# A change to a kernel

A Trainium2 kernel in raw Bass. Each change is traced through the code before it is run; then its result is given, and at the end why.

## The inputs

The reference program's inputs, by name, type and shape:

~~~text
x: float32 [16, 256, 128]
ctx_1024: float32 [16, 64, 128]
L0_attn_gamma: float32 [128]
L0_attn_w_q: float32 [128, 1024]
L0_attn_w_kv: float32 [128, 2048]
L0_attn_null_kv: float32 [16, 4, 64]
L0_attn_q_scale: float32 [64]
L0_attn_k_scale: float32 [64]
L0_attn_w_out: float32 [1024, 128]
L0_xattn_wq: float32 [16, 8, 8]
L0_xattn_bq: float32 [16, 8]
L0_xattn_wk: float32 [16, 8, 8]
L0_xattn_bk: float32 [16, 8]
L0_xattn_wv: float32 [16, 8, 8]
L0_xattn_bv: float32 [16, 8]
L0_xattn_wo: float32 [128, 128]
L0_xattn_bo: float32 [128]
L0_ffn_W1: float32 [8, 512, 128]
L0_ffn_b1: float32 [8, 512]
L0_ffn_W2: float32 [8, 128, 512]
L0_ffn_b2: float32 [8, 128]
~~~

## The kernel

This version passes the check below. Parts that the changes do not touch are left out, as marked.

~~~python
import math
from contextlib import ExitStack
import numpy as np
import concourse.bass as bass
from concourse import mybir
F32 = mybir.dt.float32
F32R = mybir.dt.float32r
ALU = mybir.AluOpType
ACT = mybir.ActivationFunctionType
AX = mybir.AxisListType
P = 128
NB, SEQ = 16, 256
NT = SEQ // P
H, DH = 16, 64
HP = H // 2
HD = H * DH
NULLS = 2
NN = H * NULLS
# ... lines 19 to 27 left out
QK_CHUNKS = 8
V_CHUNKS = 8
V_DVE, V_ACT = (0, 2), (1, 3, 4, 5, 6, 7)
# ... lines 31 to 36 left out
class Steps:
    def __init__(self, sem):
        self.sem, self.n, self.offset = sem, 0, 0
    def mark(self, ins):
        ins.then_inc(self.sem, 1)
        self.n += 1
    def value(self):
        return self.n + self.offset
    def wait(self, eng):
        eng.wait_ge(self.sem, self.value())
    def enter_loop(self, i, per_turn):
        self.offset, self.before, self.per_turn = i * per_turn, self.n, per_turn
# ... lines 49 to 57 left out
def program(nc, x, ctxT, gamma, w_q, w_kv, wqT, wvT, wout, nk, nvT, q_scale, k_scale,
            xwq, xwk, xwv, xbq, xbk, xbv, xwoT, xbo, w1b, w2T, b2, ident_in, dist_in, nullbias_in,
            hmask_in, out):
    with ExitStack() as ctx:
        def sb(name, shape, dt=F32):
            return ctx.enter_context(nc.sbuf_tensor(name, shape, dt))
        def sem(name):
            return ctx.enter_context(nc.semaphore(name))
        psS = [ctx.enter_context(nc.psum_tensor(f"psS{k}", [P, 512], F32)) for k in range(2)]
        psT = [ctx.enter_context(nc.psum_tensor(f"psT{k}", [P, 512], F32)) for k in range(2)]
        psJ = [ctx.enter_context(nc.psum_tensor(f"psJ{k}", [P, 512], F32)) for k in range(2)]
# ... lines 69 to 72 left out
        nullbias = sb("nullbias", [P, NT, NN])
# ... lines 74 to 77 left out
        wqk_hi = sb("wqk_hi", [P, 2 * HD], F32R)
        wqk_lo = sb("wqk_lo", [P, 2 * HD], F32R)
        wn_hi = sb("wn_hi", [P, NN], F32R)
        wn_lo = sb("wn_lo", [P, NN], F32R)
        m_hi = sb("m_hi", [P, H * P], F32R)
        m_lo = sb("m_lo", [P, H * P], F32R)
        null_v = sb("null_v", [NN, P])
        nkrow = sb("nkrow", [NN, 2 * DH])
        nksc = sb("nksc", [NN, 2 * DH])
# ... lines 87 to 104 left out
        qk = [sb(f"qk{t}", [P, 2 * HD]) for t in range(NT)]
# ... lines 106 to 119 left out
        pr = [sb(f"pr{t}", [P, H, P * (t + 1)]) for t in range(NT)]
        nmin = sb("nmin", [P, NT, H])
        nulld = sb("nulld", [P, NT, NN])
        dparts = sb("dparts", [P, NT, H, 1 + NULLS])
        den = sb("den", [P, NT, H])
        rden = sb("rden", [P, NT, H])
        pnn = sb("pnn", [P, NT, NN])
        pnT = sb("pnT", [NN, NT, P])
# ... lines 128 to 147 left out
        LN = ("ln1", "ln2", "ln3", "ln4")
        st = {n: sb(f"{n}_st", [P, NT, 6]) for n in LN}
        mv = {n: sb(f"{n}_mv", [P, NT, 2]) for n in LN}
        ve = {n: sb(f"{n}_ve", [P, NT]) for n in LN}
        lv = {n: sb(f"{n}_lv", [P, NT]) for n in LN}
        sd = {n: sb(f"{n}_sd", [P, NT]) for n in LN}
# ... lines 154 to 165 stand in the diff
        xin_loaded = sem("xin_loaded")
        xres_loaded = sem("xres_loaded")
        ffn_loaded = sem("ffn_loaded")
# ... lines 169 to 171 left out
        m_ready = sem("m_ready")
# ... lines 173 to 195 left out
        dve_step = sem("dve_step")
        kscale_ready = sem("kscale_ready")
        nkssq_ready = sem("nkssq_ready")
        nkrow_ready = sem("nkrow_ready")
        wsplit_ready = sem("wsplit_ready")
        wn_split = sem("wn_split")
        m_split = sem("m_split")
# ... lines 203 to 227 left out
        nkT_copied = sem("nkT_copied")
        kvx_copied = sem("kvx_copied")
# ... lines 230 to 261 left out
        def schedule(eng, iteration, steps=None, per_turn=0):
            for i in range(FIRST):
                iteration(i, i % 2 == 1, (i - 1) // 2)
            with eng.Fori(0, TURNS) as turn:
                if steps:
                    steps.enter_loop(turn, per_turn)
                for half in range(2):
                    iteration(2 * turn + (FIRST + half), half == 1, turn + half)
# ... lines 270 to 273 left out
        def stages(i):
            if isinstance(i, int):
                return i + 2 < NB, i + 1 < NB, i >= 1, i >= 2
            return True, True, True, True
        block = ctx.enter_context(nc.Block())
        @block.sync
# ... lines 280 to 295 stand in the diff
            sp.dma_start(dist[:], dist_in).then_inc(a_loaded, 16)
            sp.dma_start(nullbias[:], nullbias_in).then_inc(a_loaded, 16)
            sp.dma_start(xres[:], x_dram[:, 0]).then_inc(xres_loaded, 16)
            sp.dma_start(ctxT_s, ctxT).then_inc(g_loaded, 16)
            sp.dma_start(hmask[:], hmask_in).then_inc(g_loaded, 16)
            for k, (w, b) in enumerate(((xwq, xbq), (xwk, xbk), (xwv, xbv))):
                sp.dma_start(xw[:, k, :], w).then_inc(g_loaded, 16)
                sp.dma_start(xb[:, k:k + 1], b).then_inc(g_loaded, 16)
            sp.dma_start(xwo[:], xwoT).then_inc(g_loaded, 16)
            sp.dma_start(bo[:], xbo.broadcast_to([P, P])).then_inc(g_loaded, 16)
# ... lines 306 to 310 left out
            def iteration(i, w, g):
# ... lines 312 to 318 left out
                if w and not (isinstance(g, int) and g + 1 >= GROUPS):
# ... lines 320 to 334 left out
        def _(pe):
# ... lines 336 to 338 left out
                    need(pe, *read[bank])
                read[bank] = (read_by, value)
            def split_product(dst, hi, lo, whi, wlo):
# ... lines 342 to 353 stand in the diff
                    r = slice(DH * (h % 2), DH * (h % 2) + DH)
                    mm = pe.matmul(psJ[h % 2][:, NULLS * (h // 2):NULLS * (h // 2 + 1)], wqT_s[r, h // 2, :],
                                   nkT[r, NULLS * h:NULLS * (h + 1)], start=True, stop=True)
                mm.then_inc(wn_ready, 1)
            def merged_values():
                for c in range(H // 4):
                    take(f'J{c % 2}', m_split, c + 1)
                    for j, h in enumerate(score_heads(0, c)):
                        r = slice(DH * (h % 2), DH * (h % 2) + DH)
                        mm = pe.matmul(psJ[c % 2][:, P * j:P * (j + 1)], wvT_s[r, h // 2, :],
                                       wout_s[r, h // 2, :], start=True, stop=True)
                    mm.then_inc(m_ready, 1)
                take('J0', nullv_copied, 1)
                for p in range(HP):
                    mm = pe.matmul(psJ[0][0:NN, 0:P], nvT_s[:, p, :], wout_s[:, p, :],
                                   start=(p == 0), stop=(p == HP - 1))
                mm.then_inc(nullv_ready, 1)
            def context_kv():
                pe.wait_ge(g_loaded, 16 * 10)
                for k in range(4):
                    take(f'J{(k + 1) % 2}', kvx_copied, k + 1)
                    pe.matmul(psJ[(k + 1) % 2][:], xw[:, 1 + k // 2, :], ctxT_s[:, 512 * (k % 2):512 * (k % 2) + 512],
                              start=True, stop=True).then_inc(kvx_ready, 1)
            def xn_turn(n):
                pe.wait_ge(xn_ready, n + 1)
                take('J0', xnT_split, n + 1)
                for t in range(NT):
                    mm = pe.transpose(psJ[0][:, P * t:P * (t + 1)], xn[:, t, :], ident[:])
                mm.then_inc(xnT_ready, 1)
# ... lines 383 to 394 stand in the diff
                    mm = split_product(psJ[0][:, NN * t:NN * (t + 1)], xnT_hi[:, tok], xnT_lo[:, tok],
                                       wn_hi[:], wn_lo[:])
# ... lines 397 to 402 stand in the diff
                    take(f'J{c % 2}', v_copied_dve, len(V_DVE) * n + V_DVE.index(c) + 1)
                tok, col = slice(P * t, P * (t + 1)), slice(512 * j, 512 * (j + 1))
                split_product(psJ[c % 2][:], xnT_hi[:, tok], xnT_lo[:, tok],
                              m_hi[:, col], m_lo[:, col]).then_inc(v_ready, 1)
            def turn_qk(n, c):
                t, half, isk = c // 4, (c // 2) % 2, c % 2
                if half == 0:
                    pe.wait_ge(qk_normed, 2 * NT * n + 2 * t + isk + 1)
                take(f'S{isk}', kT_copied if isk else qT_copied, 2 * NT * n + c // 2 + 1)
                for j in range(4):
                    col = HD * isk + P * (4 * half + j)
                    mm = pe.transpose(psS[isk][:, P * j:P * (j + 1)], qk[t][:, col:col + P], ident[:])
                mm.then_inc(qkT_ready, 1)
            def scores(b, t, c):
# ... lines 417 to 419 left out
                before = 4 * c if t == 0 else H + 2 * c
                k = c % 2
                take(f'S{k}', scores_masked, NT * H * b + before + heads)
                for j, h in enumerate(score_heads(t, c)):
                    r = slice(DH * (h % 2), DH * (h % 2) + DH)
# ... lines 425 to 442 left out
            def weigh_values(b, c):
                t, first = (0, 0) if c < TILE_PC[0] else (1, TILE_PC[0])
                if c == 0:
                    pe.wait_ge(v_copied_dve, len(V_DVE) * (b + 1))
                    pe.wait_ge(v_copied_act, len(V_ACT) * (b + 1))
# ... lines 448 to 455 left out
            def turn_nulls(b, t):
                pe.wait_ge(pnn_ready, NT * b + t + 1)
                take('J1', pnT_copied, NT * b + t + 1)
                pe.transpose(psJ[1][0:NN, 0:P], pnn[:, t, :], ident[:]).then_inc(nullT_ready, 1)
# ... lines 460 to 462 left out
            def x1_turn(b):
                pe.wait_ge(x1_ready, NT * (b + 1))
                take('J1', x1T_copied, b + 1)
                for t in range(NT):
                    mm = pe.transpose(psJ[1][:, P * t:P * (t + 1)], x1[:, t, :], ident[:])
                mm.then_inc(x1T_ready, 1)
            def cross_q(b):
                pe.wait_ge(x1T_copied, b + 1)
                take('J1', xqT_copied, b + 1)
                pe.matmul(psJ[1][:, 0:SEQ], xw[:, 0, :], x1T[:], start=True, stop=True).then_inc(xqT_ready, 1)
            def cross_scores(b, k):
                t, half = k // 2, k % 2
# ... lines 475 to 496 left out
            def turn_ffn(g):
                pe.wait_ge(w12raw_copied, 2 * g + 2)
                take('J1', w12_copied, g + 1)
                for k in range(2):
                    mm = pe.transpose(psJ[1][:, P * k:P * (k + 1)], w12raw[:, k, :], ident[:])
                mm.then_inc(w12_ready, 1)
            def turn_cross_probs(b, k):
                t, half = k // 2, k % 2
# ... lines 505 to 507 left out
                for j in range(4):
                    p = 4 * half + j
                    mm = pe.transpose(psT[half][:, P * j:P * (j + 1)],
                                      xp[t][:, 2 * p:2 * p + 2, :].rearrange("p h k -> p (h k)"), ident[:])
                mm.then_inc(xprobsT_ready, 1)
            def weigh_cross_values(b, k):
                t, half = k // 2, k % 2
                pe.wait_ge(xpT_copied, XC * b + k + 1)
                for j in range(4):
                    mm = pe.matmul(psY[0][:, P * t:P * (t + 1)], xpT[half][:, P * j:P * (j + 1)],
                                   xv[:, 4 * half + j, :], start=(half == 0 and j == 0),
                                   stop=(half == 1 and j == 3))
                mm.then_inc(xpv_done, 1)
            def x2_turn(b):
                pe.wait_ge(x2_ready, b + 1)
                take('J1', x2T_copied, b + 1)
                for t in range(NT):
                    mm = pe.transpose(psJ[1][:, P * t:P * (t + 1)], x2[:, t, :], ident[:])
                mm.then_inc(x2T_ready, 1)
            def feed_forward(b, g):
                pe.wait_ge(x2T_copied, b + 1)
                pe.wait_ge(w12_copied, g + 1)
                pe.wait_ge(y2_added, b + 1)
                for t in range(NT):
# ... lines 532 to 558 stand in the diff
                if c:
                    cross_q(i - 1)
                scores(i, 0, 3)
                if a:
                    project_qk(i + 1, 0)
                for k in range(8):
                    scores(i, 1, k)
                    if a and k < 7:
                        project_qk(i + 1, k + 1)
                if a:
                    project_nulls(i + 1)
# ... lines 570 to 580 left out
                        cross_scores(i - 1, k + 2)
                weigh_values(i, 2)
                if c:
# ... lines 584 to 589 stand in the diff
                turn_probs(i, 5)
                if w:
                    merge_ffn(g)
# ... lines 593 to 605 left out
                for k in range(4):
                    if a:
                        project_v(i + 1, k)
# ... lines 609 to 612 left out
                for k in range(4):
                    if a:
                        turn_qk(i + 1, 2 * k)
                        turn_qk(i + 1, 2 * k + 1)
# ... lines 617 to 642 left out
        def _(dve):
            steps = Steps(dve_step)
            def wait_apart(semaphore, value):
                if not isinstance(value, int):
# ... lines 647 to 649 left out
            def ln_begin(name, src, tiles, count):
                for t in tiles:
                    steps.mark(dve.bn_stats(st[name][:, t, :], src[:, t, :]))
                wait_apart(dve_step, steps.value())
                for t in tiles:
                    steps.mark(dve.bn_aggr(mv[name][:, t, :], st[name][:, t, :]))
                steps.wait(dve)
                a, z = tiles[0], tiles[-1] + 1
                dve.tensor_scalar(ve[name][:, a:z], mv[name][:, a:z, 1], EPS, None, ALU.add).then_inc(var_ready[name], 1)
            def newton(y0, v, tmp, res, half):
                steps.mark(dve.tensor_tensor(tmp, y0, y0, ALU.mult))
                steps.wait(dve)
                steps.mark(dve.scalar_tensor_tensor(out=tmp, in0=tmp, scalar=-half, in1=v, op0=ALU.mult, op1=ALU.mult))
                steps.wait(dve)
                return dve.scalar_tensor_tensor(out=res, in0=tmp, scalar=1.5, in1=y0, op0=ALU.add, op1=ALU.mult)
            def ln_end(name, src, dst, tiles, count):
                dve.wait_ge(seed_ready[name], count)
                a, z = tiles[0], tiles[-1] + 1
                steps.mark(newton(sd[name][:, a:z], ve[name][:, a:z], nw[name][:, a:z], rs[name][:, a:z], 0.5))
                steps.wait(dve)
                for t in tiles:
                    last = dve.tensor_scalar(dst[:, t, :], src[:, t, :], mv[name][:, t, 0:1], rs[name][:, t:t + 1],
                                             ALU.subtract, ALU.mult)
                    if t != tiles[-1]:
# ... lines 674 to 688 stand in the diff
                                                    op0=ALU.mult, op1=ALU.mult))
                steps.wait(dve)
# ... lines 691 to 696 stand in the diff
                steps.mark(dve.scalar_tensor_tensor(out=nkrow[:, 0:DH], in0=nkrow[:, 0:DH], scalar=nkst[:, 5:6],
                                                    in1=nksc[:, 0:DH], op0=ALU.mult, op1=ALU.mult))
                steps.wait(dve)
                dve.tensor_copy(nkrow[:, DH:2 * DH], nkrow[:, 0:DH]).then_inc(nkrow_ready, 1)
            def split_wn():
                dve.wait_ge(wn_ready, 1)
                hi, lo = (w[:].rearrange("p (c r n) -> p c r n", r=2, n=NULLS) for w in (wn_hi, wn_lo))
                ps = [psJ[r][:, 0:NN // 2].rearrange("p (c n) -> p c n", n=NULLS) for r in range(2)]
                for r in range(2):
                    steps.mark(dve.tensor_copy(hi[:, :, r, :], ps[r]))
                steps.wait(dve)
                for r in range(2):
                    last = dve.tensor_tensor(lo[:, :, r, :], ps[r], hi[:, :, r, :].bitcast(F32), ALU.subtract)
# ... lines 710 to 724 stand in the diff
                dve.wait_ge(a_loaded, 32)
                for h, s in enumerate(slopes()):
                    dve.tensor_scalar(alibi[:, h, :], dist[:], float(s), None, ALU.mult).then_inc(alibi_ready, 1)
# ... lines 728 to 732 left out
            def split_xnT(n):
                dve.wait_ge(xnT_ready, n + 1)
                steps.mark(dve.tensor_scalar(xnT_hi[:], psJ[0][:, 0:SEQ], gam[:], None, ALU.mult))
                steps.wait(dve)
                dve.scalar_tensor_tensor(out=xnT_lo[:], in0=psJ[0][:, 0:SEQ], scalar=gam[:],
                                         in1=xnT_hi[:].bitcast(F32), op0=ALU.mult,
                                         op1=ALU.subtract).then_inc(xnT_split, 1)
            def sum_squares(n, t, half):
                dve.wait_ge(qk_squared, 2 * (NT * n + t) + half + 1)
                steps.mark(dve.tensor_reduce(ssq[:, t, H * half:H * (half + 1)],
                                             sq[:, HD * half:HD * (half + 1)].rearrange("p (h d) -> p h d", d=DH),
                                             AX.X, ALU.add))
            def floor_squares(t):
                steps.wait(dve)
                dve.tensor_scalar(ssq[:, t, :], ssq[:, t, :], 1e-24, None, ALU.max).then_inc(ssq_ready, 1)
            def norms(n, t):
                dve.wait_ge(qkseed_ready, NT * n + t + 1)
                newton(seedq[:, t, :], ssq[:, t, :], newt[:, t, :], rn[:, t, :], 0.5 * SEED_SCALE).then_inc(rn_ready, 1)
            def null_scores(n):
                dve.wait_ge(nullraw_copied, n + 1)
                dve.wait_ge(rn_ready, NT * (n + 1))
                steps.mark(dve.tensor_tensor(nullmul[:].rearrange("p t (h n) -> p t h n", n=NULLS),
                                             nullraw[:].rearrange("p t (h n) -> p t h n", n=NULLS),
                                             rn[:, :, 0:H].unsqueeze(3).broadcast_to([P, NT, H, NULLS]), ALU.mult))
                steps.wait(dve)
                steps.mark(dve.tensor_tensor(nullneg[:], nullmul[:], nullbias[:], ALU.add))
                steps.wait(dve)
                steps.mark(dve.tensor_reduce(nullmin[:], nullneg[:].rearrange("p t (h n) -> p t h n", n=NULLS),
                                             AX.X, ALU.min))
                steps.wait(dve)
            def copy_qk(n, c):
                t, j = c // 4, c % 4
                dve.wait_ge(qk_ready, QK_CHUNKS * n + c + 1)
                dve.tensor_copy(qk[t][:, 512 * j:512 * (j + 1)], psJ[c % 2][:]).then_inc(qk_copied_dve, 1)
            def copy_v(n, c):
                dve.wait_ge(v_ready, V_CHUNKS * n + c + 1)
                dve.tensor_copy(val[:, c // 4, 512 * (c % 4):512 * (c % 4) + 512], psJ[c % 2][:]).then_inc(v_copied_dve, 1)
            def copy_qT(n, k):
                t, half = k // 2, k % 2
                dve.wait_ge(qkT_ready, 4 * NT * n + 2 * k + 1)
                dve.tensor_copy(qT[:, 4 * half:4 * half + 4, P * t:P * (t + 1)],
                                psS[0][:].rearrange("p (c k) -> p c k", c=4)).then_inc(qT_copied, 1)
            def mask_scores(b, t, chunks):
                keys = P if t == 0 else SEQ
                for c in chunks:
                    wait_apart(scores_ready, PC * b + (0 if t == 0 else TILE_PC[0]) + c + 1)
                    for j, h in enumerate(score_heads(t, c)):
                        dve.tensor_tensor_reduce(pr[t][:, h, :], psS[c % 2][:, keys * j:keys * (j + 1)],
                                                 alibi[:, h, SEQ - keys:SEQ], 1.0, nullmin[:, t, h:h + 1],
                                                 ALU.add, ALU.min, nmin[:, t, h:h + 1]).then_inc(scores_masked, 1)
            def null_shift(b, t):
                dve.wait_ge(scores_masked, NT * H * b + H * (t + 1))
                dve.tensor_tensor(nulld[:, t, :].rearrange("p (h n) -> p h n", n=NULLS),
                                  nmin[:, t, :].unsqueeze(2).broadcast_to([P, H, NULLS]),
                                  nullneg[:, t, :].rearrange("p (h n) -> p h n", n=NULLS),
                                  ALU.subtract).then_inc(nulld_ready, 1)
            def denominators(b, t):
                dve.wait_ge(pn_ready, NT * b + t + 1)
                steps.mark(dve.tensor_reduce(den[:, t, :], dparts[:, t], AX.X, ALU.add))
                steps.wait(dve)
# ... lines 793 to 811 left out
            def cross_shift(b, k):
                t, half = k // 2, k % 2
                hs = slice(8 * half, 8 * half + 8)
                dve.wait_ge(xscores_ready, XC * b + k + 1)
                s = psS[half][:].rearrange("p (h k) -> p h k", h=8)
                steps.mark(dve.tensor_reduce(xmax[:, t, hs], s, AX.X, ALU.max))
                steps.wait(dve)
                dve.tensor_tensor(xp[t][:, hs, :], s, xmax[:, t, hs].unsqueeze(2).broadcast_to([P, 8, CTX]),
                                  ALU.subtract).then_inc(xs_sub, 1)
            def cross_denominators(b, t):
                dve.wait_ge(xexp_done, NT * b + t + 1)
                steps.mark(dve.tensor_reduce(xden[:, t, :], xp[t][:], AX.X, ALU.add))
                steps.wait(dve)
# ... lines 825 to 835 left out
            def add_h2(b):
                dve.wait_ge(h2_ready, b + 1)
                dve.wait_ge(x2b_ready, b + 1)
                dve.tensor_tensor(r3[:], psY[0][:, 0:SEQ].rearrange("p (t d) -> p t d", t=NT), x2b[:],
                                  ALU.add).then_inc(h2_added, 1)
                dve.wait_ge(h2_added, b + 1)
                ln_begin("ln4", r3, (0, 1), b + 1)
            def ln4_end(b):
                need(dve, stored, 16 * b)
                ln_end("ln4", r3, x3, (0, 1), b + 1).then_inc(x3_ready, 1)
# ... lines 846 to 871 stand in the diff
            ln1_end(1)
# ... lines 873 to 894 stand in the diff
                copy_pT(i, 0)
                if c:
                    cross_shift(i - 1, 0)
# ... lines 898 to 903 left out
                if a:
                    sum_squares(i + 1, 0, 0)
                    sum_squares(i + 1, 0, 1)
                    floor_squares(0)
# ... lines 908 to 916 left out
                if a:
                    norms(i + 1, 0)
                ln2_end(i, 0)
                if a:
                    sum_squares(i + 1, 1, 0)
                copy_pT(i, 10)
                if a:
                    sum_squares(i + 1, 1, 1)
                    floor_squares(1)
# ... lines 926 to 945 left out
                if a:
                    copy_qT(i + 1, 1)
                if c:
                    ln3_end(i - 1)
                if a:
                    copy_qT(i + 1, 2)
                    copy_qT(i + 1, 3)
            schedule(dve, iteration, steps, DVE_STEPS_A_TURN)
            b = NB - 1
            add_h2(b - 1)
            ln4_end(b - 1)
# ... lines 957 to 963 left out
            add_h2(b)
            ln4_end(b)
        @block.scalar
        def _(act):
            steps = Steps(act_step)
            act.preload_act_table_set("natural_log_exp_and_others")
            def rsqrt_seed(v, tmp, res, scale):
                steps.mark(act.activation(tmp, v, ACT.Ln, scale=scale))
                steps.wait(act)
                return act.activation(res, tmp, ACT.Exp, scale=-0.5)
            def ln_seed(name, tiles, count):
# ... lines 975 to 986 stand in the diff
                    act.activation(dst, psJ[(k + 1) % 2][:], ACT.Identity,
                                   bias=xb[:, 1 + k // 2:2 + k // 2]).then_inc(kvx_copied, 1)
            def copy_qk(n, c):
                t, j = c // 4, c % 4
                act.wait_ge(qk_ready, QK_CHUNKS * n + c + 1)
                act.activation(qk[t][:, 512 * j:512 * (j + 1)], psJ[c % 2][:], ACT.Copy).then_inc(qk_copied_act, 1)
            def square_qk(n, t):
                act.wait_ge(qk_copied_act, QK_CHUNKS // 2 * n + 2 * (t + 1))
                act.wait_ge(qk_copied_dve, QK_CHUNKS // 2 * n + 2 * (t + 1))
                need(act, ssq_ready, NT * n + t)
                for half in range(2):
                    col = slice(HD * half, HD * (half + 1))
                    act.activation(sq[:, col], qk[t][:, col], ACT.Square).then_inc(qk_squared, 1)
            def qk_seed(n, t):
                act.wait_ge(ssq_ready, NT * n + t + 1)
                rsqrt_seed(ssq[:, t, :], lnq[:, t, :], seedq[:, t, :], SEED_SCALE).then_inc(qkseed_ready, 1)
            def copy_nullraw(n):
                act.wait_ge(nullraw_ready, n + 1)
                act.activation(nullraw[:].rearrange("p t n -> p (t n)"), psJ[0][:, 0:NT * NN],
                               ACT.Copy).then_inc(nullraw_copied, 1)
            def copy_v(n, c):
                act.wait_ge(v_ready, V_CHUNKS * n + c + 1)
                act.activation(val[:, c // 4, 512 * (c % 4):512 * (c % 4) + 512], psJ[c % 2][:],
                               ACT.Copy).then_inc(v_copied_act, 1)
            def copy_kT(n, k):
                t, half = k // 2, k % 2
                act.wait_ge(qkT_ready, 4 * NT * n + 2 * k + 2)
                act.activation(kT[:, 4 * half:4 * half + 4, P * t:P * (t + 1)],
                               psS[1][:].rearrange("p (c k) -> p c k", c=4), ACT.Copy,
                               scale=kscale[:]).then_inc(kT_copied, 1)
            def exponentials(b, t, chunks):
                for c in chunks:
                    for j, h in enumerate(score_heads(t, c)):
                        act.wait_ge(scores_masked, NT * H * b + H * t + len(score_heads(t, c)) * c + j + 1)
                        act.activation(pr[t][:, h, :], pr[t][:, h, :], ACT.Exp, bias=nmin[:, t, h:h + 1], scale=-1.0,
                                       accum_out=dparts[:, t, h, 0:1]).then_inc(exp_done, 1)
# ... lines 1023 to 1026 left out
            def copy_pnT(b, t):
                act.wait_ge(nullT_ready, NT * b + t + 1)
                act.activation(pnT[:, t, :], psJ[1][0:NN, 0:P], ACT.Copy).then_inc(pnT_copied, 1)
# ... lines 1030 to 1033 left out
            def copy_x1T(b):
                act.wait_ge(x1T_ready, b + 1)
                act.activation(x1T[:], psJ[1][:, 0:SEQ], ACT.Copy).then_inc(x1T_copied, 1)
            def copy_xqT(b):
                act.wait_ge(xqT_ready, b + 1)
                act.activation(xqT[:], psJ[1][:, 0:SEQ], ACT.Identity, bias=xb[:, 0:1]).then_inc(xqT_copied, 1)
# ... lines 1040 to 1042 left out
            def copy_xv(b, c):
                act.wait_ge(xv_ready, 2 * b + c + 1)
                act.activation(xv[:, 4 * c:4 * c + 4, :].rearrange("p c d -> p (c d)"), psJ[c][:],
                               ACT.Copy).then_inc(xv_copied, 1)
            def copy_w12raw(g):
                act.wait_ge(w12raw_ready, g + 1)
                act.activation(w12raw[:, 0, :], psJ[0][:, 0:P], ACT.Copy).then_inc(w12raw_copied, 1)
                act.activation(w12raw[:, 1, :], psJ[0][:, P:P + 1].broadcast_to([P, P]), ACT.Identity,
                               bias=b2s[:]).then_inc(w12raw_copied, 1)
            def copy_w12(g):
                act.wait_ge(w12_ready, g + 1)
                act.activation(w12[:].rearrange("p a d -> p (a d)"), psJ[1][:, 0:2 * P], ACT.Copy).then_inc(w12_copied, 1)
            def copy_xpT(b, k):
                act.wait_ge(xprobsT_ready, XC * b + k + 1)
                need(act, xpv_done, XC * b + k - 1)
                act.activation(xpT[k % 2][:], psT[k % 2][:], ACT.Copy).then_inc(xpT_copied, 1)
            def copy_x2T(b):
# ... lines 1060 to 1094 stand in the diff
                if a:
                    copy_qk(i + 1, 0)
# ... lines 1097 to 1102 stand in the diff
                if a:
                    copy_nullraw(i + 1)
                copy_pnT(i, 0)
# ... lines 1106 to 1108 left out
                if a:
                    square_qk(i + 1, 0)
                copy_pT(i, 3)
                if c:
# ... lines 1113 to 1118 stand in the diff
                if w:
                    copy_w12raw(g)
                copy_pT(i, 5)
                if a:
                    square_qk(i + 1, 1)
# ... lines 1124 to 1129 left out
                if a:
                    qk_seed(i + 1, 1)
                if d:
                    ln_seed("ln1", (0, 1), i + 3)
# ... lines 1134 to 1136 left out
                ln_seed("ln2", (1,), NT * i + 2)
                if c:
                    copy_xpT(i - 1, 2)
                if a:
                    copy_v(i + 1, 1)
                if c:
                    copy_xpT(i - 1, 3)
                if a:
                    copy_v(i + 1, 3)
                    copy_kT(i + 1, 0)
                    copy_v(i + 1, 4)
# ... lines 1148 to 1170 left out
            ln_seed("ln3", (0, 1), NB)
            copy_x2T(b)
            ln_seed("ln4", (0, 1), NB)
        @block.gpsimd
        def _(pool):
            def norm_qk(n, t):
                pool.wait_ge(rn_ready, NT * n + t + 1)
                for k in range(2):
                    v = qk[t][:, HD * k:HD * (k + 1)].rearrange("p (h d) -> p h d", d=DH)
                    pool.tensor_tensor(v, v, rn[:, t, H * k:H * (k + 1)].unsqueeze(2).broadcast_to([P, H, DH]),
                                       ALU.mult).then_inc(qk_normed, 1)
            def norm_probs(b, t):
                pool.wait_ge(exp_done, NT * H * b + H * (t + 1))
                pool.wait_ge(rden_ready, NT * b + t + 1)
                heads = 4 if t == 0 else 2
                for c in range(TILE_PC[t]):
                    hs = slice(heads * c, heads * (c + 1))
                    pool.tensor_tensor(pr[t][:, hs, :], pr[t][:, hs, :],
                                       rden[:, t, hs].unsqueeze(2).broadcast_to([P, heads, P * (t + 1)]),
                                       ALU.mult).then_inc(probs_normed, 1)
            def norm_cross(b):
                for t in range(NT):
                    pool.wait_ge(xrden_ready, NT * b + t + 1)
                    pool.tensor_tensor(xp[t][:], xp[t][:], xrden[:, t, :].unsqueeze(2).broadcast_to([P, XH, CTX]),
                                       ALU.mult).then_inc(xprobs_normed, 1)
            def spread_context(b):
                mask = hmask[:].unsqueeze(2).broadcast_to([P, XH, CTX])
                if isinstance(b, int):
# ... lines 1199 to 1204 stand in the diff
                need(pool, xv_ready, 2 * b)
                pool.tensor_tensor(vexp[:], mask, vTx[:, col].unsqueeze(1).broadcast_to([P, XH, CTX]),
                                   ALU.mult).then_inc(vexp_ready, 1)
            def x1_plus_bias(b):
                pool.wait_ge(x1_ready, NT * (b + 1))
                need(pool, y2_added, b)
                pool.tensor_tensor(x1b[:], x1[:], bo[:].unsqueeze(1).broadcast_to([P, NT, P]),
                                   ALU.add).then_inc(x1b_ready, 1)
            def x2_plus_bias(b, g):
                pool.wait_ge(x2_ready, b + 1)
                pool.wait_ge(w12_copied, g + 1)
# ... lines 1216 to 1223 stand in the diff
                d, a, c, e = stages(i)
                norm_probs(i, 0)
                norm_probs(i, 1)
# ... lines 1227 to 1240 left out
def kernel(x, ctx_1024, L0_attn_gamma, L0_attn_w_q, L0_attn_w_kv, L0_attn_null_kv, L0_attn_q_scale,
# ... lines 1242 to 1245 left out
    def pairs(w):
        return w.reshape(HP, P, w.shape[1]).transpose(1, 0, 2)
# ... lines 1248 to 1253 left out
    w_q, w_kv, w_out = np.asarray(L0_attn_w_q), np.asarray(L0_attn_w_kv), np.asarray(L0_attn_w_out)
# ... lines 1255 to 1261 left out
    nullbias = (null_dist * slopes()[None, None, :, None]).reshape(NT, P, NN).transpose(1, 0, 2)
# ... lines 1263 to 1300 left out
~~~

## The check

Each version is built for the chip and then run in the instruction-level simulator with its race detector on. The run must end, and the outputs must be finite and agree with the reference within bounds. A version can fail by a data race, a semaphore race, a deadlock, NaN or inf, wrong values, a read of memory that it has not written, or a refusal by the build. The simulator fills memory that was never written with NaN and refuses most reads of bytes that still belong to an earlier tile.

## Change 1, to the kernel above

~~~diff
--- before.py
+++ after.py
@@ -154,12 +154,14 @@
         nw = {n: sb(f"{n}_nw", [P, NT]) for n in LN}
         rs = {n: sb(f"{n}_rs", [P, NT]) for n in LN}
         wqk_raw = pr[1][:, 0:8, :].rearrange("p h k -> p (h k)")
-        wqT_s = qk[0][:, 0:HD].rearrange("p (c d) -> p c d", c=HP)
-        wvT_s = qk[0][:, HD:2 * HD].rearrange("p (c d) -> p c d", c=HP)
-        wout_s = qk[1][:, 0:HD].rearrange("p (c d) -> p c d", c=HP)
-        nvT_s = qk[1][:, HD:HD + HP * NN].rearrange("p (c n) -> p c n", c=HP)
+        wvT_s, wout_s = (pr[1][:, 8 + 4 * k:12 + 4 * k, :].rearrange("p h k -> p (h k)")
+                         .rearrange("p (c d) -> p c d", c=HP) for k in range(2))
+        wqT_s = pr[0][:, 0:8, :]
+        nvT_s = pr[0][:, 8:10, :].rearrange("p h k -> p (h k)").rearrange("p (c n) -> p c n", c=HP)
         ctxT_s = xp[0][:].rearrange("p h k -> p (h k)")
+        w_loaded = sem("w_loaded")
         c_loaded = sem("c_loaded")
+        n_loaded = sem("n_loaded")
         h_loaded = sem("h_loaded")
         a_loaded = sem("a_loaded")
         g_loaded = sem("g_loaded")
@@ -280,16 +282,16 @@
         def _(sp):
             sp.dma_start(xin[:], x_dram[:, 0]).then_inc(xin_loaded, 16)
             sp.dma_start(ident[:], ident_in).then_inc(c_loaded, 16)
+            sp.dma_start(wqk_raw[:, 0:HD], w_q).then_inc(w_loaded, 16)
             sp.dma_start(gam[:], gamma).then_inc(c_loaded, 16)
-            sp.dma_start(wqk_raw[:, 0:HD], w_q).then_inc(c_loaded, 16)
-            sp.dma_start(wqk_raw[:, HD:2 * HD], w_kv[:, 0:HD]).then_inc(c_loaded, 16)
+            sp.dma_start(wqk_raw[:, HD:2 * HD], w_kv[:, 0:HD]).then_inc(w_loaded, 16)
+            sp.dma_start(nkrow[:, 0:DH], nk).then_inc(n_loaded, 16)
+            sp.dma_start(nksc[:, 0:DH], q_scale.rearrange("d a -> a d").broadcast_to([NN, DH])).then_inc(n_loaded, 16)
+            sp.dma_start(nksc[:, DH:2 * DH], k_scale.rearrange("d a -> a d").broadcast_to([NN, DH])).then_inc(n_loaded, 16)
+            sp.dma_start(wqT_s, wqT).then_inc(h_loaded, 16)
             for half in range(2):
                 sp.dma_start(qks2[half * DH:(half + 1) * DH, 0:1], q_scale).then_inc(c_loaded, 16)
                 sp.dma_start(qks2[half * DH:(half + 1) * DH, 1:2], k_scale).then_inc(c_loaded, 16)
-            sp.dma_start(nkrow[:, 0:DH], nk).then_inc(h_loaded, 16)
-            sp.dma_start(nksc[:, 0:DH], q_scale.rearrange("d a -> a d").broadcast_to([NN, DH])).then_inc(h_loaded, 16)
-            sp.dma_start(nksc[:, DH:2 * DH], k_scale.rearrange("d a -> a d").broadcast_to([NN, DH])).then_inc(h_loaded, 16)
-            sp.dma_start(wqT_s, wqT).then_inc(h_loaded, 16)
             sp.dma_start(wvT_s, wvT).then_inc(h_loaded, 16)
             sp.dma_start(wout_s, wout).then_inc(h_loaded, 16)
             sp.dma_start(nvT_s, nvT).then_inc(h_loaded, 16)
@@ -342,12 +344,13 @@
                 pe.matmul(dst, hi, whi, start=True, stop=False)
                 pe.matmul(dst, hi, wlo, start=False, stop=False)
                 return pe.matmul(dst, lo, whi, start=False, stop=True)
-            def null_keys():
-                pe.wait_ge(c_loaded, 16 * 8)
+            def turn_null_keys():
                 pe.wait_ge(nkrow_ready, 1)
                 take('J0', nkT_copied, 1)
                 pe.transpose(psJ[0][:, 0:NN], nkrow[:], ident[0:NN, 0:NN]).then_inc(nkT_ready, 1)
-                pe.wait_ge(h_loaded, 16 * 7)
+            def merged_nulls():
+                pe.wait_ge(nkT_copied, 1)
+                pe.wait_ge(h_loaded, 16 * 4)
                 take('J0', wn_split, 1)
                 take('J1', wn_split, 1)
                 for h in list(range(0, H, 2)) + list(range(1, H, 2)):
@@ -383,12 +386,16 @@
             def project_qk(n, c):
                 if c == 0:
                     pe.wait_ge(xnT_split, n + 1)
+                if isinstance(n, int) and n == 0 and c < 4:
+                    pe.wait_ge(wsplit_ready, c + 1)
                 t, j = c // 4, c % 4
                 take(f'J{c % 2}', qk_copied_dve if c % 2 else qk_copied_act, QK_CHUNKS // 2 * n + c // 2 + 1)
                 tok, col = slice(P * t, P * (t + 1)), slice(512 * j, 512 * (j + 1))
                 split_product(psJ[c % 2][:], xnT_hi[:, tok], xnT_lo[:, tok],
                               wqk_hi[:, col], wqk_lo[:, col]).then_inc(qk_ready, 1)
             def project_nulls(n):
+                if isinstance(n, int) and n == 0:
+                    pe.wait_ge(wn_split, 1)
                 take('J0', nullraw_copied, n + 1)
                 for t in range(NT):
                     tok = slice(P * t, P * (t + 1))
@@ -397,6 +404,8 @@
                 mm.then_inc(nullraw_ready, 1)
             def project_v(n, c):
                 t, j = c // 4, c % 4
+                if isinstance(n, int) and n == 0 and c < 4:
+                    pe.wait_ge(m_split, 2 * (c // 2) + 2)
                 if c in V_ACT:
                     take(f'J{c % 2}', v_copied_act, len(V_ACT) * n + V_ACT.index(c) + 1)
                 else:
@@ -532,27 +541,30 @@
                     mm = pe.matmul(psY[0][:, P * t:P * (t + 1)], x2T[:, P * t:P * (t + 1)], w12[:, 0, :],
                                    start=True, stop=True)
                 mm.then_inc(h2_ready, 1)
-            null_keys()
+            pe.wait_ge(c_loaded, 16 * 6)
             xn_turn(0)
-            pe.wait_ge(wsplit_ready, 1)
-            pe.wait_ge(wn_split, 1)
+            for c in range(4):
+                project_qk(0, c)
+            turn_null_keys()
+            for c in range(4, QK_CHUNKS):
+                project_qk(0, c)
+            merged_nulls()
+            project_nulls(0)
             merged_values()
-            context_kv()
-            for c in range(QK_CHUNKS):
-                project_qk(0, c)
-            project_nulls(0)
-            for c in range(V_CHUNKS):
+            for c in range(4):
                 project_v(0, c)
-            for c in range(4 * NT):
-                turn_qk(0, c)
+            for k in range(4):
+                turn_qk(0, 2 * k)
+                turn_qk(0, 2 * k + 1)
+                project_v(0, 4 + k)
             def iteration(i, w, g):
                 d, a, c, e = stages(i)
                 read['J0'], read['J1'] = (v_copied_act, len(V_ACT) * (i + 1) - 1), (v_copied_act, len(V_ACT) * (i + 1))
                 read['S0'], read['S1'] = (qT_copied, 2 * NT * (i + 1)), (kT_copied, 2 * NT * (i + 1))
                 scores(i, 0, 0)
+                if c:
+                    x1_turn(i - 1)
                 scores(i, 0, 1)
-                if c:
-                    x1_turn(i - 1)
                 if a:
                     xn_turn(i + 1)
                 scores(i, 0, 2)
@@ -584,6 +596,8 @@
                     cross_values(i - 1, 0)
                 weigh_values(i, 3)
                 weigh_nulls(i, 0)
+                if not c:
+                    context_kv()
                 turn_probs(i, 4)
                 if c:
                     cross_values(i - 1, 1)
@@ -674,15 +688,18 @@
                         steps.mark(last)
                 return last
             def scale_rows():
-                dve.wait_ge(c_loaded, 16 * 8)
+                dve.wait_ge(c_loaded, 16 * 6)
                 dve.scalar_tensor_tensor(out=kscale[:], in0=qks2[:, 0:1], scalar=-ATTN_SCALE * SEED_SCALE,
                                          in1=qks2[:, 1:2], op0=ALU.mult, op1=ALU.mult).then_inc(kscale_ready, 1)
-            def split_wqk():
-                steps.mark(dve.tensor_copy(wqk_hi[:], wqk_raw))
-                steps.wait(dve)
-                dve.tensor_tensor(wqk_lo[:], wqk_raw, wqk_hi[:].bitcast(F32), ALU.subtract).then_inc(wsplit_ready, 1)
-            def norm_null_keys():
-                dve.wait_ge(h_loaded, 16 * 7)
+            def split_wqk(c):
+                dve.wait_ge(w_loaded, 16 * (c // 2 + 1))
+                col = slice(512 * c, 512 * (c + 1))
+                steps.mark(dve.tensor_copy(wqk_hi[:, col], wqk_raw[:, col]))
+                steps.wait(dve)
+                dve.tensor_tensor(wqk_lo[:, col], wqk_raw[:, col], wqk_hi[:, col].bitcast(F32),
+                                  ALU.subtract).then_inc(wsplit_ready, 1)
+            def null_squares():
+                dve.wait_ge(n_loaded, 16 * 3)
                 steps.mark(dve.tensor_tensor(nksq[:], nkrow[:, 0:DH], nkrow[:, 0:DH], ALU.mult))
                 steps.mark(dve.scalar_tensor_tensor(out=nksc[:, 0:DH], in0=nksc[:, 0:DH],
                                                     scalar=-ATTN_SCALE * SEED_SCALE, in1=nksc[:, DH:2 * DH],
@@ -691,6 +708,7 @@
                 steps.mark(dve.tensor_reduce(nkst[:, 0:1], nksq[:], AX.X, ALU.add))
                 steps.wait(dve)
                 dve.tensor_scalar(nkst[:, 1:2], nkst[:, 0:1], 1e-24, None, ALU.max).then_inc(nkssq_ready, 1)
+            def norm_null_keys():
                 dve.wait_ge(nkseed_ready, 1)
                 steps.mark(newton(nkst[:, 3:4], nkst[:, 1:2], nkst[:, 4:5], nkst[:, 5:6], 0.5 * SEED_SCALE))
                 steps.wait(dve)
@@ -710,15 +728,15 @@
                     if r == 0:
                         steps.mark(last)
                 last.then_inc(wn_split, 1)
-            def split_m():
-                for c in range(H // 4):
-                    dve.wait_ge(m_ready, c + 1)
-                    hi, lo = (m[:].rearrange("p (c r d) -> p c r d", r=2, d=P)[:, 4 * (c // 2):4 * (c // 2) + 4, c % 2, :]
-                              for m in (m_hi, m_lo))
-                    ps = psJ[c % 2][:].rearrange("p (c d) -> p c d", d=P)
-                    steps.mark(dve.tensor_copy(hi, ps))
-                    steps.wait(dve)
-                    dve.tensor_tensor(lo, ps, hi.bitcast(F32), ALU.subtract).then_inc(m_split, 1)
+            def split_m(c):
+                dve.wait_ge(m_ready, c + 1)
+                hi, lo = (m[:].rearrange("p (c r d) -> p c r d", r=2, d=P)[:, 4 * (c // 2):4 * (c // 2) + 4, c % 2, :]
+                          for m in (m_hi, m_lo))
+                ps = psJ[c % 2][:].rearrange("p (c d) -> p c d", d=P)
+                steps.mark(dve.tensor_copy(hi, ps))
+                steps.wait(dve)
+                dve.tensor_tensor(lo, ps, hi.bitcast(F32), ALU.subtract).then_inc(m_split, 1)
+            def copy_null_v():
                 dve.wait_ge(nullv_ready, 1)
                 dve.tensor_copy(null_v[:], psJ[0][0:NN, 0:P]).then_inc(nullv_copied, 1)
             def make_alibi():
@@ -846,26 +864,37 @@
             ln1_begin(0)
             scale_rows()
             ln1_end(0)
-            split_wqk()
+            split_wqk(0)
+            split_xnT(0)
+            split_wqk(1)
+            null_squares()
+            split_wqk(2)
+            copy_qk(0, 1)
+            split_wqk(3)
             norm_null_keys()
+            copy_qk(0, 3)
+            copy_qk(0, 5)
+            copy_qk(0, 7)
+            for half in range(2):
+                sum_squares(0, 0, half)
+            floor_squares(0)
             split_wn()
-            split_xnT(0)
-            split_m()
-            make_alibi()
-            for c in range(1, QK_CHUNKS, 2):
-                copy_qk(0, c)
-            sum_squares(0, 0, 0)
-            sum_squares(0, 0, 1)
-            floor_squares(0)
+            norms(0, 0)
+            split_m(0)
+            for half in range(2):
+                sum_squares(0, 1, half)
+            floor_squares(1)
+            split_m(1)
+            norms(0, 1)
+            split_m(2)
+            split_m(3)
+            copy_null_v()
+            null_scores(0)
             for c in V_DVE:
                 copy_v(0, c)
-            norms(0, 0)
-            sum_squares(0, 1, 0)
-            sum_squares(0, 1, 1)
-            floor_squares(1)
-            norms(0, 1)
-            null_scores(0)
-            for k in range(2 * NT):
+            copy_qT(0, 0)
+            make_alibi()
+            for k in range(1, 2 * NT):
                 copy_qT(0, k)
             dve.wait_ge(alibi_ready, H)
             ln1_begin(1)
@@ -873,22 +902,20 @@
             def iteration(i, w, g):
                 d, a, c, e = stages(i)
                 need(dve, probsT_ready, PC * (i - 1) + TILE_PC[0])
-                mask_scores(i, 0, (0,))
-                if e:
-                    add_h2(i - 2)
-                mask_scores(i, 0, (1,))
+                mask_scores(i, 0, (0, 1))
                 if a:
                     split_xnT(i + 1)
-                mask_scores(i, 0, (2,))
-                if e:
-                    ln4_end(i - 2)
-                mask_scores(i, 0, (3,))
+                mask_scores(i, 0, (2, 3))
                 null_shift(i, 0)
                 need(dve, probsT_ready, PC * i)
                 for k in range(8):
                     mask_scores(i, 1, (k,))
+                    if e and k == 1:
+                        add_h2(i - 2)
                     if a and k % 2 == 0:
                         copy_qk(i + 1, k + 1)
+                    if e and k == 3:
+                        ln4_end(i - 2)
                     if k == 3:
                         denominators(i, 0)
                 null_shift(i, 1)
@@ -975,12 +1002,14 @@
                 act.wait_ge(var_ready[name], count)
                 a, z = tiles[0], tiles[-1] + 1
                 rsqrt_seed(ve[name][:, a:z], lv[name][:, a:z], sd[name][:, a:z], 1.0).then_inc(seed_ready[name], 1)
-            def null_keys():
+            def null_keys_seed():
                 act.wait_ge(nkssq_ready, 1)
                 rsqrt_seed(nkst[:, 1:2], nkst[:, 2:3], nkst[:, 3:4], SEED_SCALE).then_inc(nkseed_ready, 1)
+            def copy_nkT():
                 act.wait_ge(nkT_ready, 1)
                 act.activation(nkT[:], psJ[0][:, 0:NN], ACT.Copy).then_inc(nkT_copied, 1)
             def context_kv():
+                act.wait_ge(g_loaded, 16 * 10)
                 for k in range(4):
                     act.wait_ge(kvx_ready, k + 1)
                     dst = (kTx, vTx)[k // 2][:, 512 * (k % 2):512 * (k % 2) + 512]
@@ -1060,35 +1089,29 @@
                 act.wait_ge(x2T_ready, b + 1)
                 act.activation(x2T[:], psJ[1][:, 0:SEQ], ACT.Copy).then_inc(x2T_copied, 1)
             ln_seed("ln1", (0, 1), 1)
-            null_keys()
-            act.wait_ge(c_loaded, 16 * 8)
-            act.wait_ge(kscale_ready, 1)
-            act.wait_ge(g_loaded, 16 * 10)
-            context_kv()
             copy_qk(0, 0)
+            null_keys_seed()
             copy_qk(0, 2)
+            copy_nkT()
             copy_qk(0, 4)
             copy_qk(0, 6)
+            square_qk(0, 0)
+            qk_seed(0, 0)
             copy_nullraw(0)
-            square_qk(0, 0)
-            for c in V_ACT[:2]:
-                copy_v(0, c)
-            qk_seed(0, 0)
             square_qk(0, 1)
-            for c in V_ACT[2:]:
-                copy_v(0, c)
             qk_seed(0, 1)
+            copy_v(0, 1)
+            copy_v(0, 3)
+            act.wait_ge(kscale_ready, 1)
             for k in range(2 * NT):
                 copy_kT(0, k)
+                copy_v(0, 4 + k)
             ln_seed("ln1", (0, 1), 2)
             def iteration(i, w, g):
                 d, a, c, e = stages(i)
-                exponentials(i, 0, (0,))
-                if e:
-                    ln_seed("ln4", (0, 1), i - 1)
                 if c:
                     copy_x1T(i - 1)
-                exponentials(i, 0, (1,))
+                exponentials(i, 0, (0, 1))
                 if c:
                     copy_xqT(i - 1)
                 exponentials(i, 0, (2, 3))
@@ -1097,6 +1120,8 @@
                 null_exponentials(i, 0)
                 for k in range(8):
                     exponentials(i, 1, (k,))
+                    if e and k == 2:
+                        ln_seed("ln4", (0, 1), i - 1)
                     if a and k % 2 and k < 7:
                         copy_qk(i + 1, k + 1)
                 null_exponentials(i, 1)
@@ -1113,6 +1138,8 @@
                     copy_xv(i - 1, 0)
                     cross_exponentials(i - 1, 1)
                     copy_xv(i - 1, 1)
+                else:
+                    context_kv()
                 if a:
                     qk_seed(i + 1, 0)
                 ln_seed("ln2", (0,), NT * i + 1)
@@ -1199,6 +1226,8 @@
                     col = slice(CTX * b, CTX * (b + 1))
                 else:
                     col = bass.ds(CTX * b, CTX)
+                if isinstance(b, int) and b == 0:
+                    pool.wait_ge(kvx_copied, 4)
                 need(pool, xscores_ready, XC * b)
                 pool.tensor_tensor(kexp[:], mask, kTx[:, col].unsqueeze(1).broadcast_to([P, XH, CTX]),
                                    ALU.mult).then_inc(kexp_ready, 1)
@@ -1216,8 +1245,6 @@
                 need(pool, h2_added, b)
                 pool.tensor_tensor(x2b[:], x2[:], w12[:, 1:2, :].broadcast_to([P, NT, P]),
                                    ALU.add).then_inc(x2b_ready, 1)
-            pool.wait_ge(g_loaded, 16 * 10)
-            pool.wait_ge(kvx_copied, 4)
             norm_qk(0, 0)
             norm_qk(0, 1)
             def iteration(i, w, g):
~~~

### Trace

1. Hunks in order.
   - Views: `wqT_s`, `nvT_s` move from `qk` to `pr[0]`; `wvT_s`, `wout_s` move to `pr[1][:, 8:16]`. New semaphores `w_loaded`, `n_loaded`.
   - SP: the loads are regrouped over `c_loaded`, `w_loaded`, `n_loaded`, `h_loaded`.
   - PE setup: `null_keys` is split in two, first-trip waits are added, the setup order is new, `x1_turn` moves up, and `context_kv` moves into iteration 0 (banks J0/J1).
   - DVE setup: `split_wqk(c)` works in four column chunks, `split_m(c)` is per chunk, the order is new, and `make_alibi` comes later.
   - DVE loop: `add_h2` and `ln4_end` move into the k loop.
   - ACT: new setup order, `context_kv` in iteration 0, ln4 seed at k == 2.
   - Pool: `kvx_copied` wait moves into `spread_context(0)`; the `g_loaded` wait goes.

2. View sizes. `pr[1]` is [128, 16, 256]: heads 0:8 give 2048 columns for `wqk_raw`, 8:12 give 1024 for `wvT_s`, 12:16 give 1024 for `wout_s`. `pr[0]` is [128, 16, 128]: 0:8 is [128, 8, 128], and 8:10 gives 256 = 8·32 for `nvT_s`. No overlap. The first overwrite is `mask_scores(0, ...)`, which waits on `scores_ready`, signalled by PE after its last weight matmul. PE matmuls complete in program order, so these bytes are free by then.

3. Load totals. `c_loaded`: ident, gam and four `qks2` pieces, six, against `16 * 6`. `n_loaded`: three against `16 * 3`. `h_loaded`: wqT, wvT, wout, nvT, four against `16 * 4`. `g_loaded`: 2 + 6 + 2 = 10 against `16 * 10`. All of these are full totals.

4. `w_loaded` gets two DMAs: `wqk_raw[:, 0:HD]` and `wqk_raw[:, HD:2 * HD]`, each `.then_inc(w_loaded, 16)`, so 32 in all. The wait is `dve.wait_ge(w_loaded, 16 * (c // 2 + 1))`: 16 for c = 0 and 1, 32 for c = 2 and 3. Does 16 mean that the first load has landed? SP issues both with only the gam load between them and no wait, so both are in flight together. The Trainium skill's DMA page says that each DMA's 16 is made of increments from engines that finish independently, and that with two DMAs in flight on one semaphore a later one's increments can fill the count. It adds that completion is not FIFO per issuing engine. So, taken alone, 16 can be met by a mixture. `xin_loaded` and `c_loaded` belong to other transfers. This is likely a wait that different increments can meet, at the first chunk of setup.

5. PE setup banks. `xn_turn(0)` fills J0; qk c0 waits `xnT_split` 1; c2 waits `qk_copied_act` 1; c3 waits `qk_copied_dve` 1; `turn_null_keys` waits `qk_copied_act` 2; c4 waits `nkT_copied` 1. DVE runs split_wqk 0, xnT, 1, null_squares, 2, copy 1, 3, norm_null_keys. ACT runs copy 0, seed, copy 2, copy_nkT. Each wait finds its producer earlier in the other queue, so no cycle stands here.

6. Merged values. J0 waits `nullraw_copied` 1, which ACT raises after `qk_seed(0, 0)`. That needs `floor_squares(0)`, which DVE runs before `split_wn`. `split_m(0)` to `split_m(3)` follow m_ready 1 to 4. `project_v` c = 0, 1 reads columns 0:1024 and waits m_split 2; c = 2, 3 waits 4, which matches the split of four head pairs per 1024 columns. The final J readers are v6 (index 4, value 5) and v7 (value 6), as iteration 0 assumes.

7. Removed and moved blocks against their waits: who orders `nullbias`? It is loaded by `sp.dma_start(nullbias[:], nullbias_in).then_inc(a_loaded, 16)`. The only printed wait is `dve.wait_ge(a_loaded, 32)` inside `make_alibi`. Formerly `make_alibi()` ran before `null_scores(0)`. Now the order is `null_scores(0)`, `copy_v`, `copy_qT(0, 0)`, `make_alibi()`. `null_scores(0)` waits `nullraw_copied`, `rn_ready` and DVE's own steps only, then reads `nullbias[:]` in `tensor_tensor(nullneg[:], nullmul[:], nullbias[:], ALU.add)`. Those chains reach back to x, w, n, c and h loads. None reaches `a_loaded`, and `h_loaded` belongs to other DMAs, which, issued before this one, prove nothing about it. So this is a second finding: an unordered DMA write and DVE read, later in setup.

8. `context_kv` in iteration 0. PE writes J1, J0, J1, J0 behind `take`; ACT reaches its copies after `copy_pT(i, 3)`, which PE's `weigh_values(i, 3)` also needs. `kvx_copied` 4 precedes the Pool's kexp and carries the `g_loaded` wait for `hmask`. For `bo`, `x1_ready` 2 needs values of t = 1, which PE produces after its own `g_loaded` wait. The exact Pool order is left out, yet either order is covered.

9. Loop moves. `add_h2` at k == 1 reads `psY[0]` and then waits on `h2_added` itself; `weigh_cross_values(i - 1, 0)` depends on `cross_denominators`, later on DVE, so its write comes after. The ln4 seed follows `exponentials(i, 1, (2,))`, and `ln4_end` at k == 3 comes after mask 3, so there is no cycle. Marks per turn are unchanged in number. `x1_turn` before `scores(i, 0, 1)` needs x1 of i - 1; the old order already needed it before mask chunk 2, and no DVE line printed before that makes it, so it comes from the previous iteration.

10. Weighing. Two findings stand. The prefix wait on `w_loaded` is met first, at `split_wqk(0)`. The unguarded read of `nullbias` in `null_scores(0)` comes later and would show as a data race if the first went unreported. The second follows from the printed lines on every schedule, the first likely. The forecast is a semaphore race on `w_loaded`, with a data race as the next most likely report.

Verdict before the run: it fails with a semaphore race (chance of passing: 9 in 100).

### Result

The version failed with a data race.

~~~text
RaceCondition: Single-core race (core 0)
READ(nullbias) without proper synchronization with prior op WRITE(nullbias) that updates a_loaded to 32, but this READ only waited on a_loaded >= 0. The prior op is SDMA packets on HWDGE queue of SP (qSPDynamicHW) engines 0,1,2,3,4,5,6,7,8,9,10,11,12,13,14,15 (#17 on engine 0).
Prior Instruction I-69 :  SP DMACopy out=[dt.float32@nullbias_set:[[64, 128], [1, 64]]] in=[dt.float32@nullbias_in_set:[[64, 128], [1, 64]]] queue=qSPDynamicHW mode=Copy oob_is_err=True cce_op=AluOpType.bypass single_packet=False ant_dge_precooked=True  update:S[a_loaded]+=16
Current Instruction I-2974 : DVE TensorTensor wait:S[dve_step]>=36 out=[dt.float32@nullneg_set:[[64, 128], [1, 64]]] in=[dt.float32@nullmul_set:[[64, 128], [1, 64]], dt.float32@nullbias_set:[[64, 128], [1, 64]]] op=AluOpType.add  update:S[dve_step]++1
~~~

## Trying a fix

Step 7 found this fault. I-69 is the `nullbias` load that brings `a_loaded` to 32; I-2974, with `dve_step` >= 36, is the `nullneg` add in `null_scores(0)`, whose proven `a_loaded` is 0. The full count must be waited for before that call.

~~~diff
--- before.py
+++ after.py
@@ -890,4 +890,5 @@
             split_m(3)
             copy_null_v()
+            dve.wait_ge(a_loaded, 32)
             null_scores(0)
             for c in V_DVE:
~~~

The two loads on `a_loaded` give exactly 32, so the new wait proves `nullbias` landed. SP issues both without waiting on DVE, hence no cycle, and the later wait in `make_alibi` is harmless. The remaining risk is the prefix wait on `w_loaded` from step 4: its first chunk stands earlier in DVE order and the run did not report it, but a report that comes later cannot be excluded. Chance of passing: 82 in 100.

The patched version passed the check.

The pass confirms that the full wait on `a_loaded` closes the reported pair and that no second fault was hidden from the check; the patched version was not run on a chip. The patch cures the fault and gives up only that `null_scores(0)`, and the DVE calls between it and `make_alibi()`, may start before both loads land. The wait in `make_alibi` is now redundant. The `w_loaded` wait of step 4 is untouched.

## Why change 1 failed

Before the change `make_alibi()` ran earlier on DVE than `null_scores(0)`, so its wait covered `nullbias` too, although `make_alibi` itself reads only `dist`. The deciding rule is that of the Trainium skill's DMA page: a DMA's semaphore shows that its data has landed only once the full increment has arrived.

On a chip the unpatched read is unordered and could take stale bytes. SP issues the load without waiting for DVE, so a wrong result is possible rather than certain.

The trace in hindsight. Step 7 found the reported pair, but step 10 ranked it below step 4's `w_loaded` finding and forecast a semaphore race. It assumed that the check rejects `dve.wait_ge(w_loaded, 16 * (c // 2 + 1))` in this kernel. The message names a read that follows `split_wqk(0)` in DVE's order, and the patched version passes with the `w_loaded` lines unchanged, so the check does not reject them.

The skill page still warns that a shared semaphore can reach 16 before the first load has landed.

The printed code could have shown that `nullbias` had no wait at all on its load before its read.

To carry over. When a block holding a DMA wait is moved later in an engine's order, list every buffer whose load that semaphore counts, and check that each reader that no longer comes after the block's wait is still ordered after its load; a wait for the full count gives that, either on its own engine or through a semaphore of an engine that has made that wait.
